# A change to a kernel

A Trainium2 kernel in raw Bass. Each change is traced through the code before it is run; then its result is given, and at the end why.

## The inputs

From the reference program:

~~~python
kernel_name = 'mk_decoder_preln_d1_seqx_r8_393b5d'
~~~

The reference program's inputs, by name, type and shape:

~~~text
x: float32 [16, 128, 256]
ctx_512: float32 [16, 128, 64]
L0_attn_Wq: float32 [256, 2048]
L0_attn_Wk: float32 [256, 512]
L0_attn_Wv: float32 [256, 512]
L0_attn_Wo: float32 [2048, 256]
L0_attn_lam: float32 [16]
L0_xattn_Wq: float32 [2048, 256]
L0_xattn_w_kc_q: float32 [16, 128, 192]
L0_xattn_w_kc_kv: float32 [16, 128, 64]
L0_xattn_W_qr: float32 [16, 192, 64]
L0_xattn_W_kr: float32 [16, 64, 64]
L0_xattn_Wo: float32 [256, 2048]
L0_ffn_gate_w: float32 [16, 256]
L0_ffn_w1: float32 [16, 352, 256]
L0_ffn_w2: float32 [16, 256, 176]
L0_ffn_shared_w1: float32 [704, 256]
L0_ffn_shared_w2: float32 [256, 352]
~~~

## The kernel

This version passes the check below. Parts that the changes do not touch are left out, as marked.

~~~python
import concourse.bass as bass
from concourse import mybir
from contextlib import ExitStack
B, S, DM = 16, 128, 256
KT = DM // 128
CB = 4
NC = B // CB
CW = CB * S
H, HG = 16, 4
NG = H // HG
UN = B
WINDOW = 64
# ... lines 13 to 15 left out
XQ, XC = 192, 64
XT = HG * XQ // 128
XP = HG // 2
# ... lines 19 to 23 left out
RB_WQ, RB_KCQ = 0, HG * DM
RB_QR = RB_KCQ + HG * XQ
RB_KR = RB_QR + XP * 2 * 2 * XQ
RB_KV = RB_KR + XP * 128
RB_WO = RB_KV + HG * XC
RB_N = RB_WO + HG * DM
GATE_STEPS = 21
GP = 2
GB = B // GP
RC_T = 2 * KT * 128 + DM
RC_N = TG * RC_T + TG * 128
def wait(eng, sem, value):
    if isinstance(value, int) and value <= 0:
        return
    eng.wait_ge(sem, value)
def decoder_kernel(nc, x, ctx_in, in_wqk, in_wv, in_wo, in_lam, in_taba, in_rawb, in_tabb, in_kvtab,
                   in_rawc, in_gate, ident, mask, out):
    f32, f32r, bf16 = mybir.dt.float32, mybir.dt.float32r, mybir.dt.bfloat16
    ALU, ACT, AX = mybir.AluOpType, mybir.ActivationFunctionType, mybir.AxisListType
    ctx = ExitStack()
    def sem(name):
        return ctx.enter_context(nc.semaphore(name))
    def sb(stack, name, shape, dt=f32):
        return stack.enter_context(nc.sbuf_tensor(name, shape, dt))
    with ctx:
        x_sb = sb(ctx, "x_sb", [128, B, DM])
        xnf = sb(ctx, "xnf", [128, KT, B * S])
        xnh = sb(ctx, "xnh", [128, KT, B * S], f32r)
        xnl = sb(ctx, "xnl", [128, KT, B * S], f32r)
        xnt = sb(ctx, "xnt", [128, 2, CB, DM])
        stats = sb(ctx, "stats", [128, B, 6])
        mv = sb(ctx, "mv", [128, B, 2])
        veps = sb(ctx, "veps", [128, B])
        rstd = sb(ctx, "rstd", [128, B])
        mhalf = sb(ctx, "mhalf", [128, B])
        idf = sb(ctx, "idf", [128, 128])
        idb = sb(ctx, "idb", [128, 128], bf16)
        maskf = sb(ctx, "maskf", [128, 128])
# ... lines 62 to 67 stand in the diff
        rec2 = sb(ctx, "rec2", [128, 2, 4])
        ratio = sb(ctx, "ratio", [128, 2, 4])
        rho = sb(ctx, "rho", [128, 2, 4])
        rsum = sb(ctx, "rsum", [128, 2, 4])
        den = sb(ctx, "den", [128, 2, 4])
        rden = sb(ctx, "rden", [128, 2, 4])
        pt = sb(ctx, "pt", [128, 2, HG, S])
        am = ExitStack()
        raw_a = sb(am, "raw_a", [128, KT, 768])
        wah = sb(am, "wah", [128, KT, 768], f32r)
        wal = sb(am, "wal", [128, KT, 768], f32r)
# ... lines 79 to 91 stand in the diff
        wbh = sb(bm, "wbh", [128, XT, KT, 128], f32r)
        wbl = sb(bm, "wbl", [128, XT, KT, 128], f32r)
        mq = sb(bm, "mq", [128, XT, 2, 128])
        kvin = sb(bm, "kvin", [128, B, XC])
# ... lines 96 to 109 stand in the diff
        wcl = sb(cm, "wcl", [128, TG, RC_T], f32r)
        sg = sb(cm, "sg", [128, 2, CW])
# ... lines 112 to 117 stand in the diff
        gl = sb(cm, "gl", [128, B, E])
        ge = sb(cm, "ge", [128, B, E])
        gp = sb(cm, "gp", [128, B, E])
        g8 = sb(cm, "g8", [128, B, 8])
        ggt = sb(cm, "ggt", [128, B, E])
        geq = sb(cm, "geq", [128, B, E])
        gcum = sb(cm, "gcum", [128, B, E])
        gone = sb(cm, "gone", [128, B, E])
        gr1 = sb(cm, "gr1", [128, B, E])
        gr2 = sb(cm, "gr2", [128, B, E])
        gmx = sb(cm, "gmx", [128, B])
        gsum = sb(cm, "gsum", [128, B])
# ... lines 130 to 136 stand in the diff
            return ps[:, n, :]
        def quads(ap):
            return ap.rearrange("p (h k) -> p h k", k=S)
        s_x = [sem(f"x_loaded{c}") for c in range(NC)]
        s_const, s_mask, s_cst = sem("identity_loaded"), sem("mask_loaded"), sem("const_ready")
        ln_st, ln_ag, ln_var = sem("ln_stats"), sem("ln_aggr"), sem("ln_var")
        ln_rs, ln_xt = sem("ln_rstd"), sem("ln_token_major")
        ln_tp, ln_f = sem("ln_transposed"), sem("ln_feature_major")
        ln_h, ln_l, ln_l2 = sem("ln_high"), sem("ln_low_first_tile"), sem("ln_low_second_tile")
        a_raw, a_tab = sem("a_raw_loaded"), sem("a_tables_loaded")
        a_wvl, a_wld = sem("a_wv_loaded"), sem("a_weights_loaded")
        a_hi, a_lo = sem("a_w_high"), sem("a_w_low")
        a_pj, a_pf, a_k = sem("a_projected"), sem("a_projection_taken"), sem("a_k_ready")
        a_sc, a_mx, a_ex = sem("a_scores"), sem("a_negmax"), sem("a_exp")
        a_r2, a_rt, a_rh = sem("a_rec2"), sem("a_ratio"), sem("a_rho")
# ... lines 152 to 158 stand in the diff
        b_it, b_if, b_m = sem("b_item_done"), sem("b_item_taken"), sem("b_high_and_m_ready")
        b_qr, b_qs = sem("b_qr"), sem("b_qr_ready")
        b_sc, b_mx, b_ex = sem("b_scores"), sem("b_negmax"), sem("b_exp")
        b_rs, b_dn = sem("b_rsum"), sem("b_weights_normed")
        b_tp, b_pt, b_pv = sem("b_transposed"), sem("b_pt_ready"), sem("b_pv")
        b_o, b_wo, b_y = sem("b_o_ready"), sem("b_out"), sem("b_x_added")
        c_raw_s = sem("c_raw_loaded")
        c_hi, c_lo = sem("c_w_high"), sem("c_w_low")
        c_lg, c_gs, c_ge = sem("c_logits"), sem("c_gate_step"), sem("c_gate_exp")
        c_ct, c_cc = sem("c_comb_transposed"), sem("c_comb_ready")
        c_z, c_g, c_u, c_c = sem("c_gate_constants"), sem("c_gate_done"), sem("c_up_done"), sem("c_comb_spread")
        c_sg, c_hu, c_h = sem("c_silu"), sem("c_silu_up"), sem("c_hidden_ready")
        c_hr, c_l = sem("c_hidden_high"), sem("c_hidden_low")
        c_dn, c_y = sem("c_down_done"), sem("c_x_added")
        s_out, s_cst2, c_gws = sem("out_stored"), sem("mhalf_ready"), sem("c_gate_weights_loaded")
        block = ctx.enter_context(nc.Block())
        A_ITEMS = ["k", "k'", "q0", "q1", "q2", "q3", "v"]
        AN, AV = len(A_ITEMS), A_ITEMS.index("v")
        A_SLOT = {(0, 0): 0, (0, 1): 1, (1, 0): 2, (1, 1): 3, (2, 0): 4, (2, 1): 5, (3, 0): 6}
        AW = AN - 1
        A_EXTRA = {("first", 3, 1): [("ln", 3, 0)], ("first", 3, 2): [("ln", 3, 1)],
                   ("final", 11, 1): [("ln", 4, 0)], ("final", 11, 2): [("ln", 4, 1)],
                   ("final", 12, 0): [("prep", 0)], ("final", 12, 1): [("prep", 1)],
                   ("final", 13, 0): [("prep", 2)], ("final", 13, 1): [("prep", 3)], ("final", 13, 2): [("prep", 4)],
                   ("final", 14, 0): [("prep", 5)], ("final", 14, 1): [("ln", 5, 0)], ("final", 14, 2): [("ln", 5, 1)],
# ... lines 184 to 190 left out
        def bcast(tab):
            return tab.unsqueeze(1).broadcast_to([128, CB, S])
        B_STEP = [("qb", 0), ("qb", 1), ("qb", 2), ("qb", 3), ("qr", 0), ("qb", 4), ("qb", 5), ("qr", 1)]
# ... lines 194 to 203 left out
        for final_, places_ in B_PLACES.items():
            for u_ in range(UN):
                for s_ in range(3):
                    for what_ in b_slot(u_, s_, final_):
                        if what_[0] != "qr":
# ... lines 209 to 222 left out
            return (g - 1) * BN + (BF + max(B_PLACE[k] for k in B_PLACE if k[2] == (kind, t)))
        A_S, B_S = [ps[:, 0:2, :], ps[:, 2:4, :]], [ps[:, 0, :], ps[:, 1, :]]
        PTB, OB, YB, PJ, QRB = 4, 5, 6, 7, 7
        C_G, C_U, C_C = [2, 3], [4, 5], [6, 7]
        def ln_bank(c, kt):
            return 2 * (c % 2) + kt
        def a_over(eng):
            eng.wait_ge(a_y, NG * UN)
        B_EXTRA = {("final", 12, 0): [("ln", 8, 0, 2), ("ln", 8, 1, 3)],
                   ("final", 13, 0): [("ln", 9, 0, 7), ("ln", 9, 1, 2)],
                   ("final", 14, 0): [("logits", 0, 3)],
                   ("drain", 1, 0): [("ln", 10, 0, 2), ("ln", 10, 1, 3)],
                   ("drain", 2, 2): [("comb", 0, 7), ("comb", 1, 0)]}
        @block.sync
        def _(sp):
            for c in range(NC):
                if c == 0:
                    sp.dma_start(idf[:, :], ident).then_inc(s_const, 16)
                sp.dma_start(x_sb[:, CB * c:CB * (c + 1), :],
                             x[CB * c:CB * (c + 1)].rearrange("b p d -> p b d")).then_inc(s_x[c], 16)
                if c == 0:
                    sp.dma_start(raw_a[:, :, :], in_wqk[0]).then_inc(a_raw, 16)
                if c == 1:
                    sp.dma_start(taba[:, :, :], in_taba).then_inc(a_tab, 16)
                    sp.dma_start(maskf[:, :], mask).then_inc(s_mask, 16)
# ... lines 248 to 258 stand in the diff
            sp.dma_start(kvtab[:, :, :], in_kvtab).then_inc(b_ctx, 16)
            sp.dma_start(tabb[:, :, :, :], in_tabb).then_inc(b_ctx, 16)
            sp.dma_start(gw[:, :, :], in_gate).then_inc(c_gws, 16)
            with sp.Fori(0, NG - 1) as g:
                sp.wait_ge(b_if, g * BN + (BF + B_PLACE[2, 2, ("wco", 1)] + 1))
                sp.dma_start(raw_b[:, :], in_rawb[bass.ds(g + 1, 1)].rearrange("o p n -> p (o n)"))\
                  .then_inc(b_raw_s, 16)
            sp.wait_ge(b_if, b_item(NG - 1, 2, 2, ("wco", 1)) + 1)
            sp.dma_start(raw_c[:, :], in_rawc[0]).then_inc(c_raw_s, 16)
            with sp.Fori(0, CG) as g:
                sp.wait_ge(c_lo, g * TG + TG)
                sp.dma_start(raw_c[:, :], in_rawc[bass.ds(g + 1, 1)].rearrange("o p n -> p (o n)"))\
                  .then_inc(c_raw_s, 16)
            for c in range(NC):
                sp.wait_ge(c_y, (CG - 1) * NC + c + 1)
                sp.dma_start(out[CB * c:CB * (c + 1)].rearrange("b p d -> p b d"),
                             x_sb[:, CB * c:CB * (c + 1), :]).then_inc(s_out, 16)
            sp.wait_ge(c_raw_s, 16 * (CG + 1))
            sp.wait_ge(s_out, 16 * NC)
        @block.tensor
        def _(pe):
            def three_pass(out_ap, wh, wl, c):
                tok = slice(CW * c, CW * (c + 1))
                steps = [(w(kt), m[:, kt, tok]) for kt in range(KT) for w, m in ((wh, xnh), (wh, xnl), (wl, xnh))]
                for n, (w, m) in enumerate(steps):
                    last = pe.matmul(out_ap, w, m, start=n == 0, stop=n == len(steps) - 1)
                return last
            def ln_turn(m, kt, bk):
                pe.wait_ge(ln_xt, m + 1)
                for j in range(CB):
                    last = pe.transpose(quads(bank(bk))[:, j, :], xnt[:, m % 2, j, 128 * kt:128 * (kt + 1)], idf[:, :])
# ... lines 290 to 307 left out
            def b_turn(r):
                pe.wait_ge(b_kv, 5)
                for j in range(CB):
                    last = pe.transpose(quads(bank(PJ))[:, j, :], kvr[:, CB * r + j, :, :], idf[:, :])
                last.then_inc(b_kvp, 1)
            def a_project(g_to, c, item, fresh, turns=1):
                n = (g_to * NC + c) * AN + item
                wait(pe, a_pf, n + 1 - turns)
                to = PJ - (item % turns if turns > 1 else 0)
                if item == AV:
                    for j in range(CB):
                        tok = slice(S * (CB * c + j), S * (CB * c + j + 1))
                        for kt in range(KT):
                            last = pe.matmul(quads(bank(to))[:, j, :], xnf[:, kt, tok],
                                             wv[:, kt, bass.ds(g_to * 128, 128)], start=kt == 0, stop=kt == KT - 1)
                else:
# ... lines 324 to 326 left out
                    last = three_pass(bank(to), lambda kt: wah[:, kt, t], lambda kt: wal[:, kt, t], c)
                last.then_inc(a_pj, 1)
            def a_unit(g, u, first=False, final=False, drain=False):
                n, c, j = g * UN + u, u // CB, u % CB
                def slot(s):
# ... lines 332 to 338 left out
                    for what in A_EXTRA.get((a_part(first, final, drain), u, s), []):
# ... lines 340 to 351 left out
                        elif what[0] == "prep":
                            b_prep(0, what[1], bank(PJ)).then_inc(b_it, 1)
# ... lines 354 to 359 left out
                        ln_turn(2, kt, PTB + kt)
                if not drain:
                    if j == 0:
                        pe.wait_ge(a_pf, (g * NC + (c + 1)) * AN)
                        pe.wait_ge(a_k, g * NC + (c + 1))
                    wait(pe, a_ex, n - 1)
                    tok = slice(S * j, S * (j + 1))
                    for m in range(2):
                        sc = quads(A_S[u % 2][:, m, :])
                        pe.matmul(sc, idb[:, :], maskb[:, :].unsqueeze(1).broadcast_to([128, HG, S]),
                                  start=True, stop=False, skip_group_check=True)
                        for h in range(HG):
                            last = pe.matmul(sc[:, h, :], qab[:, c % 2, m, h, tok], kva[:, c % 2, m, tok],
                                             start=False, stop=h == HG - 1, skip_group_check=True)
                    last.then_inc(a_sc, 1)
                two = not (first and u < 2) and not (drain and u >= 2)
                if two:
                    pe.wait_ge(a_dn, n - 1)
                    wait(pe, a_pt, n - 2)
                    if first and u == 2:
                        pe.wait_ge(ln_h, 2 * 2 + KT)
                    for h in range(HG):
                        last = pe.transpose(quads(bank(PTB))[:, h, :], ea[:, u % 2, 0, h, :], idf[:, :])
                    last.then_inc(a_tp, 1)
                slot(1)
# ... lines 385 to 400 stand in the diff
                pe.wait_ge(b_raw_s, g_to * 16 + 16)
                p, k = t // 3, t % 3
                cols = {0: [(2 * p, 0, 128)], 1: [(2 * p, 128, 64), (2 * p + 1, 0, 64)],
                        2: [(2 * p + 1, 64, 128)]}[k]
                for kt in range(KT):
                    at = 128 * kt
                    for h, a, w in cols:
                        pe.matmul(bk[:, at:at + w],
                                  raw_b[:, RB_WQ + h * DM + 128 * kt:RB_WQ + h * DM + 128 * (kt + 1)],
                                  raw_b[:, RB_KCQ + h * XQ + a:RB_KCQ + h * XQ + a + w], start=True, stop=True)
                        at += w
                for m in range(2):
                    a = RB_QR + (2 * p + m) * 2 * XQ + 128 * k
                    last = pe.matmul(bk[:, 256 + 128 * m:384 + 128 * m], raw_b[:, a:a + 128],
                                     raw_b[:, RB_KR + 128 * p:RB_KR + 128 * (p + 1)], start=True, stop=True)
                return last
            def b_do(g_to, c, what, n):
                kind, t = what
                if kind == "qr":
                    q = (g_to * NC + c) * XP + t
                    pe.wait_ge(b_if, n + 1)
                    wait(pe, b_qs, q)
                    if isinstance(q, int) and q == XP:
                        pe.wait_ge(ln_h, 2 * 2 * NC)
                    t0, t1, t2 = 3 * t, 3 * t + 1, 3 * t + 2
                    o = bank(QRB)
# ... lines 427 to 436 left out
                bk = bank(2 + n_par(n))
                wait(pe, b_if, n - 1)
# ... lines 439 to 445 left out
                else:
                    for i in range(2):
                        h = 2 * t + i
                        last = pe.matmul(bk[64 * i:64 * i + 64, 0:DM], raw_b[:, RB_KV + h * XC:RB_KV + (h + 1) * XC],
                                         raw_b[:, RB_WO + h * DM:RB_WO + (h + 1) * DM], start=True, stop=True)
# ... lines 451 to 459 left out
            def b_unit(g, u, first=False, final=False, drain=False):
                n, c, j = g * UN + u, u // CB, u % CB
                def slot(s):
                    for what in B_EXTRA.get((a_part(first, final, drain), u, s), []):
                        if what[0] == "ln":
# ... lines 465 to 468 left out
                            if u == 13 and what[2] == 0:
                                pe.wait_ge(b_qs, XP * NG * NC)
# ... lines 471 to 486 left out
                    for what in b_slot(u, s, final):
                        ahead = c == NC - 1 or what[0] == "prep"
                        g_to = g + 1 if ahead and what[0] != "wco" else g
                        if what[0] == "qr":
# ... lines 491 to 496 left out
                if not drain:
                    if j == 0:
                        pe.wait_ge(b_qs, (g * NC + (c + 1)) * XP)
                    wait(pe, b_ex, n - 1)
                    for p in range(XP):
                        last = pe.matmul(B_S[u % 2][:, 256 * p:256 * (p + 1)],
                                         qr[:, c % 2, p, S * j:S * (j + 1)], kbd[:, u, :, :], start=True, stop=True)
                    last.then_inc(b_sc, 1)
                two = not (first and u < 2) and not (drain and u >= 2)
                if two:
                    pe.wait_ge(b_dn, n - 1)
                    wait(pe, b_pt, n - 2)
                    for h in range(HG):
                        last = pe.transpose(quads(bank(PTB))[:, h, :], eb[:, u % 2, h, :], idf[:, :])
                    last.then_inc(b_tp, 1)
                slot(1)
                if two:
                    w = (u - 2) % UN
                    pe.wait_ge(b_pt, n - 1)
                    wait(pe, b_o, n - 2)
                    for i in range(2):
                        last = pe.matmul(ps[64 * i:64 * i + 64, OB, 0:XP * S], kvr[:, w, 0, :],
                                         pt[:, u % 2, i:HG:2, :], start=True, stop=True)
                    last.then_inc(b_pv, 1)
                if not (first and u < 3):
# ... lines 522 to 524 left out
                    wait(pe, b_y, n - 3)
                    for p in range(XP):
                        last = pe.matmul(ps[:, YB, 0:DM], ob[:, (u - 3) % 2, p, :], wco[:, p, :],
                                         start=p == 0, stop=p == XP - 1)
                    last.then_inc(b_wo, 1)
                slot(2)
            def c_logits(p, bk):
# ... lines 532 to 535 left out
                for i in range(GB):
                    b = GB * p + i
                    for kt in range(KT):
                        last = pe.matmul(ps[:, bk, E * i:E * (i + 1)], xnf[:, kt, S * b:S * (b + 1)], gw[:, kt, :],
                                         start=kt == 0, stop=kt == KT - 1)
                last.then_inc(c_lg, 1)
            def c_turn(r, bk):
                pe.wait_ge(c_gs, (r // (NC // GP) + 1) * GATE_STEPS)
                tb = ps[0:KC, bk, :].bitcast(bf16)
                for j in range(CB):
                    last = pe.transpose(tb[:, S * j:S * (j + 1)], cmb[:, CB * r + j, :], idb[:, :])
# ... lines 547 to 558 left out
            pe.wait_ge(a_wld, 32)
# ... lines 560 to 571 left out
            for what in B_FIRST[item:]:
                b_do(0, 0, what, item - 1 if what[0] == "qr" else item)
                item += what[0] != "qr"
            pe.wait_ge(a_y, NG * UN)
# ... lines 576 to 586 left out
            def c_down(v, g, c, t):
                pe.wait_ge(c_l, v + 1)
                if t == 0:
                    wait(pe, c_y, g * NC + c)
                par = (TG * c + t) % 2
                for j in range(CB):
                    for i, (h_, w_) in enumerate(((hhh, wch), (hhh, wcl), (hhl, wch))):
                        last = pe.matmul(ps[:, j // 2, DM * (j % 2):DM * (j % 2 + 1)],
                                         h_[:, par, S * j:S * (j + 1)], w_[:, t, 2 * KT * 128:RC_T],
# ... lines 596 to 598 left out
            def c_unit(g, c, t, first=False):
# ... lines 600 to 603 left out
                tok = slice(CW * c, CW * (c + 1))
                if first and t == 0:
                    ln_ready(2 * NC + c)
                wait(pe, c_sg, v - 1)
                three_pass(bank(C_G[k % 2]), lambda kt: wch[:, t, 128 * kt:128 * (kt + 1)],
                           lambda kt: wcl[:, t, 128 * kt:128 * (kt + 1)], c).then_inc(c_g, 1)
                wait(pe, c_hu, v - 1)
                three_pass(bank(C_U[k % 2]), lambda kt: wch[:, t, 256 + 128 * kt:384 + 128 * kt],
                           lambda kt: wcl[:, t, 256 + 128 * kt:384 + 128 * kt], c).then_inc(c_u, 1)
                wait(pe, c_h, v - 1)
# ... lines 614 to 619 left out
                pe.matmul(bank(C_C[k % 2]), sel[:, t, :], combt[:, tok], start=True, stop=True).then_inc(c_c, 1)
# ... lines 621 to 636 left out
        def _(dve):
            def ln_stats(m):
# ... lines 639 to 641 left out
                else:
                    dve.wait_ge((a_y, b_y)[m // NC - 1], (NG - 1) * UN + CB * (c + 1))
# ... lines 644 to 654 left out
            def ln_norm(m):
                c = m % NC
                dve.wait_ge(ln_rs, m + 1)
                wait(dve, ln_tp, 2 * (m - 2) + 2)
                for j in range(CB):
                    b = CB * c + j
                    last = dve.tensor_scalar(xnt[:, c % 2, j, :], x_sb[:, b, :], mv[:, b, 0:1], rstd[:, b:b + 1],
                                             ALU.subtract, ALU.mult)
                last.then_inc(ln_xt, 1)
            def ln_low(m):
                tok = slice(CW * (m % NC), CW * (m % NC + 1))
                dve.wait_ge(ln_h, 2 * m + 1)
                dve.tensor_tensor(xnl[:, 0, tok], xnf[:, 0, tok], xnh[:, 0, tok].bitcast(f32),
                                  ALU.subtract).then_inc(ln_l, 1)
# ... lines 669 to 677 left out
            def a_take(g_to, c, item, between=lambda: None, turns=1):
# ... lines 679 to 683 left out
                src, par = quads(bank(PJ - (item % turns if turns > 1 else 0))), c % 2
                if item == 0:
                    to = ((kva[:, par, 0, :], 2), (kva[:, par, 1, :], 5))
                elif item == 1:
                    wait(dve, a_k, chunk)
# ... lines 689 to 692 left out
                for i, (dst, tab) in enumerate(to):
                    last = dve.tensor_tensor(quads(dst), src, bcast(taba[:, tab, :]), ALU.mult)
# ... lines 695 to 697 left out
            def kv_step(i):
                half = XC // 2
                if i == 0:
                    dve.wait_ge(b_ctx, 48)
                    for d in (0, half):
                        dve.tensor_tensor(kvt[:, :, d:d + half], kvin[:, :, half - d:XC - d],
                                          kvtab[:, 1, d:d + half].unsqueeze(1).broadcast_to([128, B, half]),
                                          ALU.mult).then_inc(b_kv, 1)
                elif i == 1:
                    dve.wait_ge(a_pv, NG * UN - CB)
                    dve.tensor_tensor(kvr[:, :, 0, :], kvin[:, :, :],
                                      kvtab[:, 0, :].unsqueeze(1).broadcast_to([128, B, XC]), ALU.mult).then_inc(b_kv, 1)
                else:
                    dve.wait_ge(b_kv, 3)
                    dve.tensor_tensor(kvr[:, :, 0, :], kvr[:, :, 0, :], kvt[:, :, :], ALU.add).then_inc(b_kv, 1)
                    dve.wait_ge(b_kv, 4)
                    dve.tensor_copy(kvr[:, :, 1, :], kvr[:, :, 0, :]).then_inc(b_kv, 1)
# ... lines 715 to 720 left out
            def a_rho(n, par, g):
                dve.wait_ge(a_rt, n + 1)
                dve.tensor_tensor(rho[:, par, :], ratio[:, par, :], nlam[:, bass.ds(g * HG, HG)], ALU.mult)\
                   .then_inc(a_rh, 1)
            def a_diff(n, par):
                dve.wait_ge(a_rh, n + 1)
                for h in range(HG):
                    last = dve.scalar_tensor_tensor(out=ea[:, par, 0, h, :], in0=ea[:, par, 1, h, :],
                                                    scalar=rho[:, par, h:h + 1], in1=ea[:, par, 0, h, :],
                                                    op0=ALU.mult, op1=ALU.add)
                last.then_inc(a_df, 1)
            def a_den(n, par):
                dve.wait_ge(a_re, n + 1)
                dve.scalar_tensor_tensor(out=den[:, par, :], in0=sums[:, par, 0:4], scalar=DIFF_EPS,
                                         in1=rsum[:, par, :], op0=ALU.mult, op1=ALU.add).then_inc(a_dd, 1)
            def a_rden(n, par):
                dve.wait_ge(a_dd, n + 1)
                dve.reciprocal(rden[:, par, :], den[:, par, :]).then_inc(a_cb, 1)
            def add_x(b, done, n, added):
                dve.wait_ge(done, n + 1)
                dve.tensor_tensor(x_sb[:, b, :], ps[:, YB, 0:DM], x_sb[:, b, :], ALU.add).then_inc(added, 1)
            def a_unit(g, u, first=False, final=False, drain=False):
                n, c, j = g * UN + u, u // CB, u % CB
                one = not (first and u < 1) and not (drain and u >= 1)
                two = not (first and u < 2) and not (drain and u >= 2)
                def slot(s, between):
                    if not drain and (j, s) in A_SLOT and not (final and c == NC - 1):
                        a_take(g + 1 if c == NC - 1 else g, (c + 1) % NC, A_SLOT[j, s], between)
                    else:
                        between()
                    for what in A_EXTRA.get((a_part(first, final, drain), u, s), []):
                        if what[0] == "prep":
                            b_take(what, what[1], None, what[1], bank(PJ))
                        if what[0] == "qb":
# ... lines 755 to 760 stand in the diff
                    a_rden(n - 2, u % 2)
                if one:
                    a_rec2(n - 1, (u - 1) % 2)
                slot(0, (lambda: a_ratio(n - 1, (u - 1) % 2)) if one else (lambda: None))
                if one:
                    a_rho(n - 1, (u - 1) % 2, g if u else g - 1)
                    a_diff(n - 1, (u - 1) % 2)
                if not drain:
                    dve.wait_ge(a_sc, n + 1)
                    wait(dve, a_ex, n - 1)
                    dve.tensor_reduce(negmax[:, u % 2, :], A_S[u % 2].rearrange("p m (h k) -> p (m h) k", k=S),
                                      axis=AX.X, op=ALU.max, negate=True).then_inc(a_mx, 1)
                slot(1, lambda: None)
                if first and u == 0:
                    ln_norm(2)
                    ln_stats(3)
                if first and u == 1:
                    ln_low(2)
                    ln_norm(3)
                if first and u == 4:
                    ln_low(3)
                if final and u == 8:
                    ln_stats(4)
                if final and u == 10:
                    ln_norm(4)
                if final and u == 12:
                    ln_low(4)
                    ln_stats(5)
                    kv_step(0)
                if final and u == 13:
                    ln_norm(5)
                    kv_step(1)
                if final and u == 14:
                    kv_step(2)
                if final and u == 15:
                    ln_stats(6)
                    ln_low(5)
                if drain and u == 0:
                    ln_norm(6)
                if drain and u == 2:
                    ln_low(6)
                slot(2, lambda: None)
            def b_take(what, n, par, m_done, bk=None):
                kind, t = what
                if kind == "qr":
                    return
                if bk is None:
                    bk = bank(2 + par)
                dve.wait_ge(b_it, n + 1)
                if kind == "qb":
                    for m in range(2):
                        last = dve.tensor_tensor(quads(qcs[:, t, m, :]), quads(bk), bcast(tabb[:, t % 3, m, :]),
                                                 ALU.mult)
                elif kind == "prep":
                    dve.wait_ge(b_m, m_done + 1)
                    last = dve.tensor_tensor(wbl[:, t, :, :].rearrange("p k n -> p (k n)"), bk[:, 0:256],
                                             wbh[:, t, :, :].rearrange("p k n -> p (k n)").bitcast(f32), ALU.subtract)
                else:
                    last = dve.tensor_copy(wco[:, t, :], bk[:, 0:DM])
                last.then_inc(b_if, 1)
            def b_unit(g, u, first=False, final=False, drain=False):
                n = g * UN + u
                def slot(s):
                    if drain:
                        return
                    for what in b_slot(u, s, final):
                        if what[0] != "qr":
                            b_take(what, b_item(g, u, s, what), b_places(g)[u, s, what] % 2, (g + 1) * XT + what[1])
                slot(0)
                if not drain:
                    dve.wait_ge(b_sc, n + 1)
                    wait(dve, b_ex, n - 1)
                    dve.tensor_reduce(negmax[:, u % 2, 0:HG], quads(B_S[u % 2]), axis=AX.X, op=ALU.max,
                                      negate=True).then_inc(b_mx, 1)
                if not (first and u < 1) and not (drain and u >= 1):
                    par = (u - 1) % 2
                    dve.wait_ge(b_ex, n)
                    wait(dve, b_dn, n - 2)
                    dve.reciprocal(rsum[:, par, :], sums[:, par, 0:HG]).then_inc(b_rs, 1)
# ... lines 840 to 877 left out
            def c_zero():
                dve.wait_ge(b_qr, XP * NG * NC)
# ... lines 880 to 884 left out
            def gate_take(p, bk):
                dve.wait_ge(c_lg, p + 1)
                step(dve.tensor_copy(gl[:, GB * p:GB * (p + 1), :],
                                     ps[:, bk, 0:GB * E].rearrange("p (b e) -> p b e", e=E)))
            def gate(p, i):
# ... lines 890 to 917 left out
                else:
                    step(dve.tensor_copy(cmb[:, bs, 0:E], gp[:, bs, :]))
                    step(dve.tensor_tensor(gr1[:, bs, :], gp[:, bs, :], cmb[:, bs, 0:E], ALU.subtract))
                    step(dve.tensor_copy(cmb[:, bs, E:2 * E], gr1[:, bs, :]))
                    step(dve.tensor_tensor(gr2[:, bs, :], gr1[:, bs, :], cmb[:, bs, E:2 * E], ALU.subtract))
# ... lines 923 to 940 left out
            dve.wait_ge(a_wld, 32)
            dve.tensor_scalar(nlam[:, :], nlam[:, :], -1.0, None, ALU.mult).then_inc(a_nl, 1)
            dve.wait_ge(a_nl, 1)
# ... lines 944 to 953 left out
            dve.wait_ge(a_wo, NG * UN)
            item = XT + 4
            for what in B_FIRST[item:]:
                b_take(what, item, item % 2, what[1])
                item += what[0] != "qr"
# ... lines 959 to 968 left out
            def c_add(v, c, added):
                dve.wait_ge(c_dn, v + 1)
                for i in range(2):
                    dst = x_sb[:, CB * c + 2 * i:CB * c + 2 * i + 2, :].rearrange("p b d -> p (b d)")
                    last = dve.tensor_tensor(dst, bank(i), dst, ALU.add)
                last.then_inc(c_y, 1)
            def c_unit(g, c, t, first=False):
# ... lines 976 to 979 left out
                dve.tensor_tensor(hu[:, par, :], bank(C_U[par]), sg[:, par, :], ALU.mult).then_inc(c_hu, 1)
# ... lines 981 to 984 left out
                dve.tensor_tensor(hh[:, par, :], bank(C_C[par]), hu[:, par, :], ALU.mult).then_inc(c_h, 1)
                dve.wait_ge(c_hr, v + 1)
                dve.tensor_tensor(hhl[:, par, :], hh[:, par, :], hhh[:, par, :].bitcast(f32), ALU.subtract)\
# ... lines 988 to 1011 left out
        def _(act):
            def copy(dst, src):
                return act.activation(dst, src, ACT.Copy)
            def ln_take(m, kt, bk):
                tok = slice(CW * (m % NC), CW * (m % NC + 1))
                act.wait_ge(ln_tp, 2 * m + kt + 1)
                copy(xnf[:, kt, tok], bank(bk)).then_inc(ln_f, 1)
                copy(xnh[:, kt, tok], bank(bk)).then_inc(ln_h, 1)
# ... lines 1020 to 1023 left out
            def a_high(g_to, tile):
                act.wait_ge(a_raw, g_to * 16 + 16)
                t = slice(128 * tile, 128 * (tile + 1))
                copy(wah[:, :, t], raw_a[:, :, t]).then_inc(a_hi, 1)
            def a_take_v(g_to, c, turns=1):
                act.wait_ge(a_pj, (g_to * NC + c) * AN + (AV + 1))
                copy(quads(kva[:, c % 2, 2, :]), quads(bank(PJ - AV % turns))).then_inc(a_pf, 1)
            def exps(n, u, maps, mx, ex, free, dst):
                par = u % 2
                act.wait_ge(mx, n + 1)
                wait(act, free, n - 1)
                for m in range(maps):
                    for h in range(HG):
                        i = m * HG + h
                        src = (A_S[par][:, m, :] if maps == 2 else B_S[par])
                        last = act.activation(dst(m, h), quads(src)[:, h, :], ACT.Exp, bias=negmax[:, par, i:i + 1],
                                              accum_out=sums[:, par, i:i + 1])
                last.then_inc(ex, 1)
            def a_unit(g, u, first=False, final=False, drain=False):
                n, c, j = g * UN + u, u // CB, u % CB
                def slot(s):
                    for what in A_EXTRA.get((a_part(first, final, drain), u, s), []):
                        if what[0] == "ln":
                            ln_take(what[1], what[2], PJ)
                        elif what[0] == "prep":
                            b_take(0, 0, what, what[1], None, bank(PJ))
                        elif what[0] == "kbd":
                            r = what[1]
                            act.wait_ge(b_kvp, r + 1)
                            if r == 0:
                                act.wait_ge(b_kz, 1)
                            for i in range(2):
                                rows = slice(64 * i, 64 * i + 64)
                                last = copy(kbd[rows, CB * r:CB * (r + 1), i, :], quads(bank(PJ))[rows])
                            last.then_inc(b_kvc, 1)
                    if drain or (j, s) not in A_SLOT or (final and c >= NC - 2 and not (c == NC - 2 and (j, s) == (3, 0))):
                        return
                    item = A_SLOT[j, s]
                    if item == AV:
                        a_take_v(g + 1 if c == NC - 1 else g, (c + 1) % NC)
                    elif c == NC - 2:
                        act.wait_ge(a_pj, (g * NC + (NC - 1)) * AN + (item + 1))
                        a_high(g + 1, item)
                slot(0)
                two = not (first and u < 2) and not (drain and u >= 2)
                if two:
                    act.wait_ge(a_tp, n - 1)
                    wait(act, a_pv, n - 3)
                    copy(pt[:, u % 2, :, :], quads(bank(PTB))).then_inc(a_pt, 1)
                if not (first and u < 1) and not (drain and u >= 1):
                    act.wait_ge(a_df, n)
                    par = (u - 1) % 2
                    wait(act, a_dd, n - 2)
                    for h in range(HG):
# ... lines 1078 to 1090 stand in the diff
                slot(2)
            def b_take(g_to, c, what, n, par, bk=None):
                kind, t = what
                if kind == "qr":
                    act.wait_ge(b_qr, (g_to * NC + c) * XP + (t + 1))
                    copy(qr[:, c % 2, t, :], bank(QRB)).then_inc(b_qs, 1)
                elif kind == "prep":
                    act.wait_ge(b_it, n + 1)
                    if bk is None:
                        bk = bank(2 + par)
                    copy(wbh[:, t, :, :].rearrange("p k n -> p (k n)"), bk[:, 0:256])
                    copy(mq[:, t, :, :].rearrange("p k n -> p (k n)"), bk[:, 256:512]).then_inc(b_m, 1)
            def b_unit(g, u, first=False, final=False, drain=False):
                n, c = g * UN + u, u // CB
                def slot(s):
                    for what in B_EXTRA.get((a_part(first, final, drain), u, s), []):
                        if what[0] == "ln":
                            ln_take(*what[1:])
                        elif what[0] == "comb":
                            c_take_comb(*what[1:])
                    if final and s == 2 and u >= UN - CB:
                        c_high(0, u - (UN - CB))
                    if final and (u, s) == (UN - 1, 2):
                        c_high(0, TG - 1)
                    if final and (u, s) == (UN - 1, 1):
# ... lines 1116 to 1118 left out
                    for what in b_slot(u, s, final):
                        if what[0] in ("qr", "prep"):
                            item = None if what[0] == "qr" else b_item(g, u, s, what)
# ... lines 1122 to 1125 left out
                if two:
                    act.wait_ge(b_tp, n - 1)
                    wait(act, b_pv, n - 3)
                    copy(pt[:, u % 2, :, :], quads(bank(PTB))).then_inc(b_pt, 1)
# ... lines 1130 to 1132 left out
                if two:
                    act.wait_ge(b_pv, n - 1)
                    wait(act, b_wo, n - 3)
                    copy(ob[:, (u - 2) % 2, :, :].rearrange("p k n -> p (k n)"), ps[:, OB, 0:XP * S]).then_inc(b_o, 1)
# ... lines 1137 to 1139 left out
            def c_high(g_to, t):
                act.wait_ge(c_raw_s, g_to * 16 + 16)
                s0 = TG * RC_T + 128 * t
                copy(sel[:, t, :], raw_c[0:KC, s0:s0 + 128])
                copy(wch[:, t, :], raw_c[:, RC_T * t:RC_T * (t + 1)]).then_inc(c_hi, 1)
# ... lines 1145 to 1148 left out
            def c_take_comb(r, bk):
                act.wait_ge(c_ct, r + 1)
                copy(combt[:, CW * r:CW * (r + 1)], ps[0:KC, bk, :].bitcast(bf16)[:, 0:CW]).then_inc(c_cc, 1)
# ... lines 1152 to 1169 left out
            act.wait_ge(a_wo, NG * UN)
# ... lines 1171 to 1182 left out
            def c_unit(g, c, t, first=False):
# ... lines 1184 to 1186 left out
                wait(act, c_hu, v - 1)
                act.activation(sg[:, par, :], bank(C_G[par]), ACT.Silu).then_inc(c_sg, 1)
# ... lines 1189 to 1191 left out
                wait(act, c_dn, v - 1)
                copy(hhh[:, par, :], hh[:, par, :]).then_inc(c_hr, 1)
# ... lines 1194 to 1209 left out
        def _(pool):
# ... lines 1211 to 1214 left out
            def ln_low(m):
                tok = slice(CW * (m % NC), CW * (m % NC + 1))
                pool.wait_ge(ln_h, 2 * m + 2)
                pool.tensor_tensor(xnl[:, 1, tok], xnf[:, 1, tok], xnh[:, 1, tok].bitcast(f32),
                                   ALU.subtract).then_inc(ln_l2, 1)
# ... lines 1220 to 1224 left out
            def a_low(g_to, tile):
                pool.wait_ge(a_hi, g_to * AW + (tile + 1))
                t = slice(128 * tile, 128 * (tile + 1))
                pool.tensor_tensor(wal[:, :, t], raw_a[:, :, t], wah[:, :, t].bitcast(f32), ALU.subtract)\
# ... lines 1229 to 1234 left out
            def norm(n, par, ready, done, src, rec):
                pool.wait_ge(ready, n + 1)
                pool.tensor_tensor(src[:, par, :, :], src[:, par, :, :],
                                   rec[:, par, :].unsqueeze(2).broadcast_to([128, HG, S]), ALU.mult).then_inc(done, 1)
            def a_unit(g, u, first=False, final=False, drain=False):
                n, c, j = g * UN + u, u // CB, u % CB
                if not (first and u < 2):
                    norm(n - 2, u % 2, a_cb, a_dn, ea[:, :, 0, :, :], rden)
# ... lines 1243 to 1270 left out
            def c_low(g_to, t):
                pool.wait_ge(c_hi, g_to * TG + (t + 1))
                pool.tensor_tensor(wcl[:, t, :], raw_c[:, RC_T * t:RC_T * (t + 1)], wch[:, t, :].bitcast(f32),
                                   ALU.subtract).then_inc(c_lo, 1)
# ... lines 1275 to 1329 left out
_OUT = ((B, S, DM), "float32")
def _tables(np):
    f = np.float32
    pos = np.arange(S, dtype=f)
# ... lines 1334 to 1346 left out
    b_tab = np.stack([np.tile(cq, (2, 1)).reshape(3, 128, S), np.tile(sq, (2, 1)).reshape(3, 128, S)])
    b_tab = b_tab.transpose(2, 1, 0, 3)
    ck, sk = table(XC, True)
    sk = np.concatenate([-sk[:, :XC // 2], sk[:, XC // 2:]], axis=1)
    kv = np.stack([ck, sk], axis=1)
    q, k = np.arange(S)[:, None], np.arange(S)[None, :]
# ... lines 1353 to 1362 left out
def kernel(**inputs):
# ... lines 1364 to 1380 left out
    a_wo = w["L0_attn_Wo"].reshape(H, 128, DM).transpose(1, 0, 2)
    a_lam = np.broadcast_to(w["L0_attn_lam"][None, :], (128, H))
    xq = w["L0_xattn_Wq"].reshape(H, 128, DM)
    kcq, kckv = w["L0_xattn_w_kc_q"], w["L0_xattn_w_kc_kv"]
    wqr, wkr = w["L0_xattn_W_qr"], w["L0_xattn_W_kr"]
    xwo = w["L0_xattn_Wo"].T.reshape(H, 128, DM)
    b_raw = np.zeros((NG, 128, RB_N), f)
    for g in range(NG):
        for i in range(HG):
            h, p = HG * g + i, i // 2
            half = slice(64 * (i % 2), 64 * (i % 2) + 64)
            b_raw[g, :, RB_WQ + i * DM:RB_WQ + (i + 1) * DM] = xq[h]
            b_raw[g, :, RB_KCQ + i * XQ:RB_KCQ + (i + 1) * XQ] = kcq[h]
            b_raw[g, :, RB_KV + i * XC:RB_KV + (i + 1) * XC] = kckv[h]
            b_raw[g, :, RB_WO + i * DM:RB_WO + (i + 1) * DM] = xwo[h]
            b_raw[g, half, RB_KR + 128 * p + 64 * (i % 2):RB_KR + 128 * p + 64 * (i % 2) + 64] = wkr[h].T
            for m, rolled in enumerate((wqr[h], np.roll(wqr[h], -(XQ // 2), axis=0))):
                a = RB_QR + (2 * p + m) * 2 * XQ + XQ * (i % 2)
                b_raw[g, half, a:a + XQ] = rolled.T
    def hidden(moe, shared, r0, r1, s0, s1):
        a = np.zeros((IT * 128, DM), f)
        a[:E * EI] = moe[:, r0:r1].reshape(E * EI, DM)
# ... lines 1403 to 1408 left out
    dn = dn.reshape(CG, TG, 128, DM).transpose(0, 2, 1, 3)
# ... lines 1410 to 1413 left out
    given = dict(x=w["x"], ctx_in=w["ctx_512"], in_wqk=np.stack(a_wqk), in_wv=a_wv, in_wo=a_wo,
                 in_lam=a_lam, in_taba=a_tab, in_rawb=b_raw, in_tabb=b_tab, in_kvtab=kvtab, in_rawc=c_raw,
# ... lines 1416 to 1426 left out
~~~

## The check

Each version is built for the chip and then run in the instruction-level simulator with its race detector on. The run must end, and the outputs must be finite and agree with the reference within bounds. A version can fail by a data race, a semaphore race, a deadlock, NaN or inf, wrong values, a read of memory that it has not written, or a refusal by the build. The simulator fills memory that was never written with NaN and refuses most reads of bytes that still belong to an earlier tile.

## Change 1, to the kernel above

~~~diff
--- before.py
+++ after.py
@@ -62,6 +62,7 @@
         maskb = sb(ctx, "maskb", [128, 128], bf16)
         raw_w = sb(ctx, "raw_w", [128, max(RB_N, RC_N)])
         raw_b, raw_c = raw_w[:, 0:RB_N], raw_w[:, 0:RC_N]
+        wo = raw_w[:, 0:H * DM].rearrange("p (h d) -> p h d", d=DM)
         gw = sb(ctx, "gw", [128, KT, E])
         negmax = sb(ctx, "negmax", [128, 2, 8])
         sums = sb(ctx, "sums", [128, 2, 8])
@@ -79,13 +80,14 @@
         wv = sb(am, "wv", [128, KT, NG * 128])
         taba = sb(am, "taba", [128, 6, S])
         ktmp = sb(am, "ktmp", [128, 2, CW])
-        sb(am, "a_gap1", [128, 2, 128])
+        sb(am, "a_gap", [128, 256])
+        woh = sb(am, "woh", [128, HG, DM], f32r)
+        wol = sb(am, "wol", [128, HG, DM], f32r)
         qab = sb(am, "qab", [128, 2, 2, HG, CW])
-        wo = sb(am, "wo", [128, H, DM])
-        sb(am, "a_gap2", [128, 512])
+        ea = sb(am, "ea", [128, 2, 2, HG, S])
         kva = sb(am, "kva", [128, 2, 3, CW])
-        ea = sb(am, "ea", [128, 2, 2, HG, S])
-        oa = sb(am, "oa", [128, 2, HG, S])
+        oah = sb(am, "oah", [128, 2, HG, S], f32r)
+        oal = sb(am, "oal", [128, 2, HG, S], f32r)
         nlam = sb(am, "nlam", [128, H])
         am.close()
         bm = ExitStack()
@@ -96,14 +98,15 @@
         tabb = sb(bm, "tabb", [128, 3, 2, S])
         kvt = sb(bm, "kvt", [128, B, XC])
         kvtab = sb(bm, "kvtab", [128, 2, XC])
-        sb(bm, "b_gap", [128, 128])
+        sb(bm, "b_gap1", [128, 128])
+        qr = sb(bm, "qr", [128, 2, XP, CW])
         kbd = sb(bm, "kbd", [128, B, 2, S])
         qcs = sb(bm, "qcs", [128, XT, 2, CW])
-        qr = sb(bm, "qr", [128, 2, XP, CW])
-        kvr = sb(bm, "kvr", [128, B, 2, XC])
         eb = sb(bm, "eb", [128, 2, HG, S])
         ob = sb(bm, "ob", [128, 2, XP, S])
         wco = sb(bm, "wco", [128, XP, DM])
+        sb(bm, "b_gap2", [128, 3 * 1024 + 16])
+        kvr = sb(bm, "kvr", [128, B, 2, XC])
         bm.close()
         cm = ExitStack()
         wch = sb(cm, "wch", [128, TG, RC_T], f32r)
@@ -112,6 +115,8 @@
         hu = sb(cm, "hu", [128, 2, CW])
         hh = sb(cm, "hh", [128, 2, CW])
         hhh = sb(cm, "hhh", [128, 2, CW], f32r)
+        hhl = sb(cm, "hhl", [128, 2, CW], f32r)
+        sb(cm, "c_gap", [128, 1024])
         combt = sb(cm, "combt", [KC, B * S], bf16)
         cmb = sb(cm, "cmb", [128, B, KC], bf16)
         sel = sb(cm, "sel", [KC, TG, 128], bf16)
@@ -130,7 +135,6 @@
         grec = sb(cm, "grec", [128, B])
         gn = sb(cm, "gn", [128, B])
         glim = sb(cm, "glim", [128, B])
-        hhl = sb(cm, "hhl", [128, 2, CW], f32r)
         cm.close()
         ps = ctx.enter_context(nc.psum_tensor("ps", [128, 8, 512], f32))
         def bank(n):
@@ -152,7 +156,8 @@
         a_df, a_re, a_dd = sem("a_difference"), sem("a_clipped"), sem("a_denominator")
         a_cb, a_dn = sem("a_norm_ready"), sem("a_weights_normed")
         a_tp, a_pt, a_pv = sem("a_transposed"), sem("a_pt_ready"), sem("a_pv")
-        a_o, a_wo, a_y, a_nl = sem("a_o_ready"), sem("a_out"), sem("a_x_added"), sem("a_nlam_ready")
+        a_woh, a_wol, a_ol = sem("a_wo_high"), sem("a_wo_low"), sem("a_o_low")
+        a_o, a_wo, a_y, a_nl = sem("a_o_high"), sem("a_out"), sem("a_x_added"), sem("a_nlam_ready")
         b_raw_s, b_ctx = sem("b_raw_loaded"), sem("b_ctx_loaded")
         b_kv, b_kz = sem("b_kv_step"), sem("b_kv_zeroed")
         b_kvp, b_kvc = sem("b_kv_transposed"), sem("b_kv_block")
@@ -248,11 +253,13 @@
             sp.dma_start(wv[:, :, :], in_wv).then_inc(a_wvl, 16)
             sp.dma_start(nlam[:, :], in_lam).then_inc(a_wld, 16)
             sp.dma_start(wo[:, :, :], in_wo).then_inc(a_wld, 16)
-            sp.dma_start(raw_b[:, :], in_rawb[0]).then_inc(b_raw_s, 16)
             with sp.Fori(0, NG - 1) as g:
                 sp.wait_ge(a_lo, g * AW + AW)
                 sp.dma_start(raw_a[:, :, :], in_wqk[bass.ds(g + 1, 1)].rearrange("o p k n -> p (o k) n"))\
                   .then_inc(a_raw, 16)
+            sp.wait_ge(a_woh, NG)
+            sp.wait_ge(a_wol, NG)
+            sp.dma_start(raw_b[:, :], in_rawb[0]).then_inc(b_raw_s, 16)
             sp.wait_ge(a_pf, NG * NC * AN)
             sp.wait_ge(a_k, NG * NC)
             sp.dma_start(kvin[:, :, :], ctx_in.rearrange("b p d -> p b d")).then_inc(b_ctx, 16)
@@ -385,16 +392,18 @@
                 if two:
                     w = (u - 2) % UN
                     pe.wait_ge(a_pt, n - 1)
-                    wait(pe, a_o, n - 2)
+                    wait(pe, a_ol, n - 2)
                     pe.matmul(bank(OB), quads(kva[:, (w // CB) % 2, 2, :])[:, w % CB, :],
                               pt[:, u % 2, :, :], start=True, stop=True).then_inc(a_pv, 1)
                 if not (first and u < 3):
-                    pe.wait_ge(a_o, n - 2)
+                    if u == 3:
+                        pe.wait_ge(a_wol, g + 1)
+                    pe.wait_ge(a_ol, n - 2)
                     wait(pe, a_y, n - 3)
                     for h in range(HG):
-                        last = pe.matmul(ps[:, YB, 0:DM], oa[:, (u - 3) % 2, h, :],
-                                         wo[:, bass.ds((g if u >= 3 else g - 1) * HG + h, 1), :],
-                                         start=h == 0, stop=h == HG - 1)
+                        for i, (o_, w_) in enumerate(((oah, woh), (oah, wol), (oal, woh))):
+                            last = pe.matmul(ps[:, YB, 0:DM], o_[:, (u - 3) % 2, h, :], w_[:, h, :],
+                                             start=h == 0 and i == 0, stop=h == HG - 1 and i == 2)
                     last.then_inc(a_wo, 1)
                 slot(2)
             def b_prep(g_to, t, bk):
@@ -755,6 +764,15 @@
                             b_take(what, BF // 2 + what[1], (BF // 2 + what[1]) % 2, None)
                 if two:
                     a_den(n - 2, u % 2)
+                if u == 3 and not drain:
+                    dve.wait_ge(a_woh, g + 1)
+                    dve.tensor_tensor(wol[:, :, :], wo[:, bass.ds(g * HG, HG), :], woh[:, :, :].bitcast(f32),
+                                      ALU.subtract).then_inc(a_wol, 1)
+                if not (first and u < 3) and not (drain and u >= 3):
+                    dve.wait_ge(a_o, n - 2)
+                    wait(dve, a_wo, n - 4)
+                    dve.tensor_tensor(oal[:, (u - 3) % 2, :, :], quads(bank(OB)),
+                                      oah[:, (u - 3) % 2, :, :].bitcast(f32), ALU.subtract).then_inc(a_ol, 1)
                 if not (first and u < 4):
                     add_x((u - 4) % UN, a_wo, n - 4, a_y)
                 if two:
@@ -1078,13 +1096,18 @@
                         last = act.activation(ea[:, par, 0, h, :], ea[:, par, 0, h, :], ACT.Relu,
                                               accum_out=rsum[:, par, h:h + 1])
                     last.then_inc(a_re, 1)
+                if u == 3 and not drain:
+                    if first:
+                        act.wait_ge(a_wld, 32)
+                    wait(act, a_wo, n - 3)
+                    copy(woh[:, :, :], wo[:, bass.ds(g * HG, HG), :]).then_inc(a_woh, 1)
                 if not drain:
                     exps(n, u, 2, a_mx, a_ex, a_tp, lambda m, h: ea[:, u % 2, m, h, :])
                 slot(1)
                 if two:
                     act.wait_ge(a_pv, n - 1)
                     wait(act, a_wo, n - 3)
-                    copy(oa[:, (u - 2) % 2, :, :], quads(bank(OB))).then_inc(a_o, 1)
+                    copy(oah[:, (u - 2) % 2, :, :], quads(bank(OB))).then_inc(a_o, 1)
                 if first and u == 1:
                     for kt in range(KT):
                         ln_take(2, kt, PTB + kt)
~~~

### Trace

1. Hunks in order.
 - `wo` becomes a view of `raw_w` (4096 of its floats), shared with `raw_b`.
 - The A stack gains `woh`, `wol`, `oah`, `oal` and loses `wo`, `oa`; `ea` and `kva` move.
 - The B stack moves `qr`, `kbd`, `qcs`, `eb`, `ob`, `wco`, `kvr`.
 - The C stack moves `hhl` and adds `c_gap`.
 - New semaphores `a_woh`, `a_wol`, `a_ol`; `a_o` now means the high half.
 - SP: the first `raw_b` load moves behind `a_woh`, `a_wol`.
 - PE: OB and YB matmuls wait on `a_ol`; three products per head.
 - DVE: `wol` at `u == 3`, `oal` each unit, both ahead of `add_x` and `a_rden`.
 - ACT: `woh` at `u == 3` after the Relu block; `oa` becomes `oah`.

2. Space, in floats per partition. `RB_N` = 3840 + 1024 = 4864. `c_high(0, u - (UN - CB))` gives t = 0 to 3 and then `TG - 1`, which reads as TG = 5, so `RC_N` = 4480 and `raw_w` is 4864. The common stack is 16384 + 2048 + 176 + 384 + 4864 + 80 + 1024 = 24960, plus 2E for `gw`. The B stack ends at 25104 + 2048 = 27152. The `[KC, ...]` tiles need KC ≤ 128 and `cmb` holds at least 2E columns, so E ≤ 64 and the sum is at most 52240 floats, 208960 bytes. The Trainium skill's SBUF page gives about 208 KiB usable, 212992 bytes. It fits.

3. Overlays. A: `woh` 7680, `wol` 8704, `qab` 9728 to 17920, `ea` to 19968, `kva` to 23040, `oah` and `oal` to 25088, `nlam` to 25104. B: `qr` 7680 to 9728, `kbd` to 13824, `qcs` to 19968, `eb` to 20992, `ob`, `wco` to 22016, `kvr` from 25104. Does `qcs` overwrite live data? Its slices t = 0 to 3 cover `qab` parity 1, the same pairing as before (old `qcs` and old parity 1 both began at 11776). Slices 4 and 5 cover `ea`. On DVE the remaining items start at `item = XT + 4`, behind `dve.wait_ge(a_wo, NG * UN)`, after every PE read of `ea`. `kbd` again covers `qab` parity 0. `qr` over `woh`/`wol` is written by ACT after `act.wait_ge(a_wo, NG * UN)`, as far as the printed lines show. `kvr` covers nothing of A. `combt` still begins where `qcs` begins.

4. Does the `raw_b` load destroy `wo` early? Readers of `wo` are the ACT copy and the DVE subtract; SP waits for four increments of each. The first reader of `raw_b` is the prep at final u = 12, behind `pe.wait_ge(b_raw_s, g_to * 16 + 16)`. By order of waits this closes, provided u = 3 of group 3 is reached.

5. Operand legality. `wol` is an all-SBUF subtract; `oal` takes one PSUM input (`quads(bank(OB))`) and one SBUF input, which the skill's PSUM page permits. `woh`, `wol`, `oah`, `oal` are f32r matmul operands, as `wah` and `xnh` are. The OB bank: ACT reads, `a_o` rises, DVE reads, `a_ol` rises, PE rewrites after `wait(pe, a_ol, n - 2)`. No two engines overlap there.

6. Steady state of `a_ol`, middle trip g = 1, u = 8, n = 24. DVE waits `a_o` ≥ 22, which is ACT's `oah` copy at n = 23. That copy waits `a_pv` ≥ 22, raised by PE at n = 23, whose wait is `a_ol` ≥ 21, raised by DVE at n = 23. Each dependence points back to an earlier unit or an earlier place in a unit, so this part runs. The last drain unit, u = 2, needs `a_ol` for output index n - 3, and DVE's condition `not (drain and u >= 3)` covers it.

7. Now u = 3 of the first group, n = 3. DVE, in program order: `a_den(n - 2, u % 2)`, then `dve.wait_ge(a_woh, g + 1)` with value 1, then `wol`, `oal`, `add_x`, `a_rden(n - 2, u % 2)`, `a_rec2`, slot 0, `a_rho`, `a_diff(n - 1, ...)`. Who raises `a_woh`? Only ACT's `copy(woh[:, :, :], wo[...]).then_inc(a_woh, 1)`, also at u = 3.

8. ACT at n = 3, in program order: slot 0; `act.wait_ge(a_tp, n - 1)` with value 2; copy to `pt`; `act.wait_ge(a_df, n)` with value 3; the Relu activations; then the `woh` copy. Can `a_df` reach 3 beforehand? `a_diff(m)` runs in DVE unit m + 1 and raises `a_df` once: unit 1 makes it 1, unit 2 makes it 2, and unit 3 makes it 3. The unit 3 call stands after `dve.wait_ge(a_woh, 1)`. So DVE waits for `a_woh`, and ACT cannot raise it until DVE raises `a_df`.

9. Is the earlier `a_tp` wait also caught? `a_tp` reaches 2 at PE unit 3, behind `pe.wait_ge(a_dn, n - 1)`, value 2. Pool's norm of index 1 raises `a_dn` to 2 after `a_cb` ≥ 2. `a_cb` reaches 2 with `a_rden(1, ...)` in DVE unit 3, again below the `a_woh` wait. ACT therefore stops at `a_tp` already. Two closed cycles exist.

10. Could the queue let DVE pass? The Trainium skill says VectorE and ScalarE are strict FIFO, and a wait in the stream holds all that follows. Could a different unit of ACT make the copy earlier? The guard `if u == 3 and not drain` stands in the same unit as the Relu block, and `a_woh` is a new name with no other increment. Lines left out elsewhere predate the name. Nothing breaks the cycle.

11. Earlier faults: units 0 to 2 run no `woh`, `wol` or `oal` instruction (`not (first and u < 3)` holds `oal` off). ACT's `oah` write at u = 2 and PE's `a_ol` waits there (value 0 or below, skipped) are harmless. The build-time space sum closed in step 2.

12. Weighing: overlays, the DMA order and the operands close; the u = 3 handshake does not. DVE stands at `a_woh` ≥ 1 while ACT stands at `a_tp` ≥ 2, and behind that at `a_df` ≥ 3, each needing DVE's later instructions. This holds on every schedule. The forecast is a hang in the fourth unit of the first group.

Verdict before the run: it deadlocks (chance of passing: 3 in 100).

### Result

The version deadlocked.

~~~text
DeadlockException: Deadlock detected!
simulate(): machine quiescent with 28 timeline(s) still parked — deadlock:
  core 0 I-11395: parked on SemWait { wait: SyncWait { sync_type: semaphore, id: 135, ant_name: Some("a_norm_ready"), wait_mode: sem_ge_imm, wait_value: Some(2), wait_reg: None }, receive_overhead_ns: 35 }
  core 0 I-11858: parked on SemWait { wait: SyncWait { sync_type: semaphore, id: 122, ant_name: Some("a_w_low"), wait_mode: sem_ge_reg, wait_value: None, wait_reg: Some("SP_tmp_70") }, receive_overhead_ns: 0 }
  core 0 I-338: parked on SemWait { wait: SyncWait { sync_type: semaphore, id: 136, ant_name: Some("a_weights_normed"), wait_mode: sem_ge_imm, wait_value: Some(2), wait_reg: None }, receive_overhead_ns: 12 }
[cut]
~~~

## Trying a fix

Steps 7 to 9 found it: `a_norm_ready` is `a_cb` and `a_weights_normed` is `a_dn`, both parked at 2 behind DVE's `a_woh` wait. The rest is cut. The repair must put ACT's `woh` copy ahead of both its `a_tp` and `a_df` waits; DVE's order may stay.

~~~diff
--- before.py
+++ after.py
@@ -1085,4 +1085,9 @@
                 slot(0)
                 two = not (first and u < 2) and not (drain and u >= 2)
+                if u == 3 and not drain:
+                    if first:
+                        act.wait_ge(a_wld, 32)
+                    wait(act, a_wo, n - 3)
+                    copy(woh[:, :, :], wo[:, bass.ds(g * HG, HG), :]).then_inc(a_woh, 1)
                 if two:
                     act.wait_ge(a_tp, n - 1)
@@ -1097,9 +1102,4 @@
                                               accum_out=rsum[:, par, h:h + 1])
                     last.then_inc(a_re, 1)
-                if u == 3 and not drain:
-                    if first:
-                        act.wait_ge(a_wld, 32)
-                    wait(act, a_wo, n - 3)
-                    copy(woh[:, :, :], wo[:, bass.ds(g * HG, HG), :]).then_inc(a_woh, 1)
                 if not drain:
                     exps(n, u, 2, a_mx, a_ex, a_tp, lambda m, h: ea[:, u % 2, m, h, :])
~~~

ACT now copies `woh` right after `slot(0)`. Its wait, `a_wo` at n - 3, is met by PE's unit u = 2, which needs nothing from DVE's unit 3, so both cycles open in every group. The old readers of `woh` and `wol` are still covered by that count. No total changes. The remaining risk is an overlay or a left-out wait never reached before the hang, chiefly at the turn from A to B. Chance of passing: 82 in 100.

The patched version passed the check.

The run confirms that the order closes in the simulator; the patched version was not run on a chip. The patch cures the fault and keeps the whole change. "The repair must" in the try is too strict: by the printed waits, DVE's `a_woh` wait and `wol` placed behind `a_diff` would open both cycles too. From the second group on, the wait for `a_wo` stands ahead of ACT's `pt` copy at `u == 3`, but it adds no order for that copy: PE raises `a_wo` to n - 3 in its unit u = 2, before it raises `a_tp` to n - 1 in its unit u = 3. In the first group "met by PE's unit u = 2" is false: the value is 0, so `wait` skips it. Ahead of ACT's `slot(0)` would likely serve too.

## Why change 1 failed

The rule comes from the code: each engine's program runs in order, and a wait may not stand ahead of work that its own producer needs. Before the change `wo` was only loaded by DMA, so DVE had no wait for ACT at that place. The skill pages describe the ScalarE and VectorE queues as strict FIFO, so a chip would hang too (not run).

The trace in hindsight. The forecast of the trace was right, and steps 7 to 9 decided it. Recounted and found to hold: 24960 common floats, A ending at 25104, B at 27152, 208960 bytes, and the n = 24 values 22 and 21. One detail of step 7 is false: at n = 3 of the first group `add_x` does not run, because its guard `not (first and u < 4)` holds it off; the forecast does not rest on it.

The patched version, which moves only ACT's `woh` block, settles in the simulator the doubts on overlays and the `raw_b` reload in steps 3 and 4. TG = 5 in step 2 was inferred from printed lines, the size being left out; step 3's guards on `qr` and `qcs` rest partly on left-out lines. No second fault showed.

To carry over. When a change adds a two-engine handshake inside a software-pipelined unit, list what the producer engine waits for ahead of its new increment, followed back through the other engines, and check that the consumer engine issues none of that after its new wait.
